# Layer-norm scaling multiply moved from VectorE to GpSimd in the node passes, with stores one pair later and the initial fill held behind the setup loads

A Trainium2 kernel in raw Bass, reviewed for correctness before it was run.

## The reference

~~~python
import numpy as np
import jax
import jax.numpy as jnp
def _softmax(x, axis=-1):
    return jax.nn.softmax(x, axis=axis)
def _gelu(x):
    return jax.nn.gelu(x, approximate=True)
def _silu(x):
    return jax.nn.silu(x)
def _sigmoid(x):
    return jax.nn.sigmoid(x)
def _layernorm(x, axis=-1, eps=1e-05):
    m = jnp.mean(x, axis=axis, keepdims=True)
    v = jnp.var(x, axis=axis, keepdims=True)
    return (x - m) / jnp.sqrt(v + eps)
def _scatter_add(tgt, idx, src, axis=0):
    return tgt.at[idx].add(src)
def _segment_sum(src, seg, n):
    return jax.ops.segment_sum(src, seg, n)
kernel_name = 'mk_gnn_resnorm_d4_gnn_r64_986ae4'
def setup_inputs(seed: int=0):
    np.random.seed(seed)
    _w = jnp.asarray
    def _rec_inputs():
        import jax
        import jax.numpy as jnp
        _gk = jax.random.key(seed)
        x = -0.0005121 + 1.001 * jax.random.normal(jax.random.fold_in(_gk, 1), (100000, 64), jnp.float32)
        src = jax.random.randint(jax.random.fold_in(_gk, 2), (50000,), 0, 100000, jnp.int32)
        dst = jnp.minimum((100000 * jax.random.uniform(jax.random.fold_in(_gk, 3), (50000,)) ** 2.0).astype(jnp.int32), 99999)
        _o = jnp.argsort(dst, stable=True)
        src = src[_o]
        dst = dst[_o]
        edge_attr_8 = -0.000153872 + 1.00011 * jax.random.normal(jax.random.fold_in(_gk, 12), (50000, 8), jnp.float32)
        edge_type_8 = jax.random.randint(jax.random.fold_in(_gk, 13), (50000,), 0, 8, jnp.int32)
        edge_weight = 0.000937891 + 0.999965 * jax.random.normal(jax.random.fold_in(_gk, 14), (50000,), jnp.float32)
        return (x, src, dst, edge_attr_8, edge_type_8, edge_weight)
    x, src, dst, edge_attr_8, edge_type_8, edge_weight = _rec_inputs()
    def _L0_gnn_setup():
        import jax, jax.numpy as jnp
        import numpy as np
        N_NODES = 50000
        N_EDGES = 12500
        D_IN = 64
        D_H0 = 64
        D_H1 = 64
        N_RELS = 8
        N_BASES = 4
        def _rel_graph_conv(h, src, dst, etype, basis, coeff, loop_w, bias):
            W = jnp.einsum('rb,bio->rio', coeff, basis)
            XW = jnp.einsum('ni,rio->rno', h, W)
            m = XW[etype, src]
            agg = jax.ops.segment_sum(m, dst, num_segments=h.shape[0])
            return agg + h @ loop_w + bias
        key = jax.random.key(seed)
        ks = jax.random.split(key, 12)
        return {'x': jax.random.normal(ks[0], (N_NODES, D_IN), dtype=jnp.float32), 'src': jax.random.randint(ks[1], (N_EDGES,), 0, N_NODES, dtype=jnp.int64), 'dst': jax.random.randint(ks[2], (N_EDGES,), 0, N_NODES, dtype=jnp.int64), 'etype': jax.random.randint(ks[3], (N_EDGES,), 0, N_RELS, dtype=jnp.int64), 'basis1': jax.random.normal(ks[4], (N_BASES, D_IN, D_H0), dtype=jnp.float32) * 0.05, 'coeff1': jax.random.normal(ks[5], (N_RELS, N_BASES), dtype=jnp.float32), 'loop_w1': jax.random.normal(ks[6], (D_IN, D_H0), dtype=jnp.float32) * 0.05, 'bias1': jnp.zeros((D_H0,), dtype=jnp.float32), 'basis2': jax.random.normal(ks[7], (N_BASES, D_H0, D_H1), dtype=jnp.float32) * 0.05, 'coeff2': jax.random.normal(ks[8], (N_RELS, N_BASES), dtype=jnp.float32), 'loop_w2': jax.random.normal(ks[9], (D_H0, D_H1), dtype=jnp.float32) * 0.05, 'bias2': jnp.zeros((D_H1,), dtype=jnp.float32)}
    _L0_gnn_all = _L0_gnn_setup()
    _L0_gnn_in = {k: v for k, v in _L0_gnn_all.items() if k in ('basis1', 'coeff1', 'loop_w1', 'bias1', 'basis2', 'coeff2', 'loop_w2', 'bias2')}
    del _L0_gnn_all
    def _L1_gnn_setup():
        import jax, jax.numpy as jnp
        import numpy as np
        N_NODES = 20000
        N_EDGES = 15625
        C = 64
        H = 64
        N_BASIS = 8
        key = jax.random.key(seed)
        ks = jax.random.split(key, 10)
        def glorot(k, shape):
            fan_in, fan_out = (shape[0], shape[1])
            lim = np.sqrt(6.0 / (fan_in + fan_out)).astype(np.float32)
            return jax.random.uniform(k, shape, jnp.float32, -lim, lim)
        return {'p': jax.random.normal(ks[0], (N_NODES, C), jnp.float32), 'idx_i': jax.random.randint(ks[1], (N_EDGES,), 0, N_NODES), 'idx_j': jax.random.randint(ks[2], (N_EDGES,), 0, N_NODES), 'basis': jax.random.normal(ks[3], (N_EDGES, N_BASIS), jnp.float32), 'pp_W': glorot(ks[4], (C, C)), 'pp_b': jnp.zeros((C,), jnp.float32), 'pi_W1': glorot(ks[5], (2 * C, H)), 'pi_b1': jnp.zeros((H,), jnp.float32), 'pi_W2': glorot(ks[6], (H, H * N_BASIS)), 'ii_W': glorot(ks[7], (H, C)), 'ii_b': jnp.zeros((C,), jnp.float32)}
    _L1_gnn_all = _L1_gnn_setup()
    _L1_gnn_in = {k: v for k, v in _L1_gnn_all.items() if k in ('pp_W', 'pp_b', 'pi_W1', 'pi_b1', 'pi_W2', 'ii_W', 'ii_b')}
    del _L1_gnn_all
    def _L2_gnn_setup():
        import jax, jax.numpy as jnp
        import numpy as np
        N_NODES = 50000
        N_EDGES = 12500
        D = 64
        def _gnn_layer(nf, traj, src, dst, We, be, Wn, bn):
            ef = jnp.concatenate([nf[src], nf[dst], traj[:, None]], axis=-1)
            msg = jax.nn.leaky_relu(ef @ We.T + be, negative_slope=0.01)
            red = jax.ops.segment_sum(msg, dst, num_segments=nf.shape[0])
            h = jnp.concatenate([nf, red], axis=-1)
            return jax.nn.leaky_relu(h @ Wn.T + bn, negative_slope=0.01)
        key = jax.random.key(seed)
        ks = jax.random.split(key, 20)
        inp = {'nf': jax.random.normal(ks[0], (N_NODES, D), dtype=jnp.float32), 'traj': jax.random.normal(ks[1], (N_EDGES,), dtype=jnp.float32), 'src': jax.random.randint(ks[2], (N_EDGES,), 0, N_NODES), 'dst': jax.random.randint(ks[3], (N_EDGES,), 0, N_NODES)}
        s = 0.05
        for l in range(3):
            inp[f'We{l}'] = jax.random.normal(ks[4 + 4 * l], (D, 2 * D + 1), dtype=jnp.float32) * s
            inp[f'be{l}'] = jax.random.normal(ks[5 + 4 * l], (D,), dtype=jnp.float32) * s
            inp[f'Wn{l}'] = jax.random.normal(ks[6 + 4 * l], (D, 2 * D), dtype=jnp.float32) * s
            inp[f'bn{l}'] = jax.random.normal(ks[7 + 4 * l], (D,), dtype=jnp.float32) * s
        return inp
    _L2_gnn_all = _L2_gnn_setup()
    _L2_gnn_in = {k: v for k, v in _L2_gnn_all.items() if k in ('We0', 'be0', 'Wn0', 'bn0', 'We1', 'be1', 'Wn1', 'bn1', 'We2', 'be2', 'Wn2', 'bn2')}
    del _L2_gnn_all
    def _L3_gnn_setup():
        import jax, jax.numpy as jnp
        import numpy as np
        N_NODES = 100000
        N_EDGES = 50000
        N_RELS = 8
        F_IN = 64
        F_OUT = 64
        key = jax.random.key(seed)
        k1, k2, k3, k4, k5, k6 = jax.random.split(key, 6)
        X = jax.random.normal(k1, (N_NODES, F_IN), dtype=jnp.float32)
        W = jax.random.normal(k2, (N_RELS, F_IN, F_OUT), dtype=jnp.float32) * 0.1
        A = jax.random.uniform(k3, (N_EDGES,), dtype=jnp.float32)
        src = jax.random.randint(k4, (N_EDGES,), 0, N_NODES, dtype=jnp.int32)
        dst = jax.random.randint(k5, (N_EDGES,), 0, N_NODES, dtype=jnp.int32)
        etype = jax.random.randint(k6, (N_EDGES,), 0, N_RELS, dtype=jnp.int32)
        return {'X': X, 'W': W, 'A': A, 'src': src, 'dst': dst, 'etype': etype}
    _L3_gnn_all = _L3_gnn_setup()
    _L3_gnn_in = {k: v for k, v in _L3_gnn_all.items() if k in ('W',)}
    del _L3_gnn_all
    return {'x': x, 'src': src, 'dst': dst, 'edge_attr_8': edge_attr_8, 'edge_type_8': edge_type_8, 'edge_weight': edge_weight, 'L0_gnn_basis1': _L0_gnn_in['basis1'], 'L0_gnn_coeff1': _L0_gnn_in['coeff1'], 'L0_gnn_loop_w1': _L0_gnn_in['loop_w1'], 'L0_gnn_bias1': _L0_gnn_in['bias1'], 'L0_gnn_basis2': _L0_gnn_in['basis2'], 'L0_gnn_coeff2': _L0_gnn_in['coeff2'], 'L0_gnn_loop_w2': _L0_gnn_in['loop_w2'], 'L0_gnn_bias2': _L0_gnn_in['bias2'], 'L1_gnn_pp_W': _L1_gnn_in['pp_W'], 'L1_gnn_pp_b': _L1_gnn_in['pp_b'], 'L1_gnn_pi_W1': _L1_gnn_in['pi_W1'], 'L1_gnn_pi_b1': _L1_gnn_in['pi_b1'], 'L1_gnn_pi_W2': _L1_gnn_in['pi_W2'], 'L1_gnn_ii_W': _L1_gnn_in['ii_W'], 'L1_gnn_ii_b': _L1_gnn_in['ii_b'], 'L2_gnn_We0': _L2_gnn_in['We0'], 'L2_gnn_be0': _L2_gnn_in['be0'], 'L2_gnn_Wn0': _L2_gnn_in['Wn0'], 'L2_gnn_bn0': _L2_gnn_in['bn0'], 'L2_gnn_We1': _L2_gnn_in['We1'], 'L2_gnn_be1': _L2_gnn_in['be1'], 'L2_gnn_Wn1': _L2_gnn_in['Wn1'], 'L2_gnn_bn1': _L2_gnn_in['bn1'], 'L2_gnn_We2': _L2_gnn_in['We2'], 'L2_gnn_be2': _L2_gnn_in['be2'], 'L2_gnn_Wn2': _L2_gnn_in['Wn2'], 'L2_gnn_bn2': _L2_gnn_in['bn2'], 'L3_gnn_W': _L3_gnn_in['W']}
def reference(x, src, dst, edge_attr_8, edge_type_8, edge_weight, L0_gnn_basis1, L0_gnn_coeff1, L0_gnn_loop_w1, L0_gnn_bias1, L0_gnn_basis2, L0_gnn_coeff2, L0_gnn_loop_w2, L0_gnn_bias2, L1_gnn_pp_W, L1_gnn_pp_b, L1_gnn_pi_W1, L1_gnn_pi_b1, L1_gnn_pi_W2, L1_gnn_ii_W, L1_gnn_ii_b, L2_gnn_We0, L2_gnn_be0, L2_gnn_Wn0, L2_gnn_bn0, L2_gnn_We1, L2_gnn_be1, L2_gnn_Wn1, L2_gnn_bn1, L2_gnn_We2, L2_gnn_be2, L2_gnn_Wn2, L2_gnn_bn2, L3_gnn_W):
    import jax
    import jax.numpy as jnp
    def _L0_gnn_ref(x, src, dst, etype, basis1, coeff1, loop_w1, bias1, basis2, coeff2, loop_w2, bias2):
        import jax, jax.numpy as jnp
        import numpy as np
        N_NODES = 50000
        N_EDGES = 12500
        D_IN = 64
        D_H0 = 64
        D_H1 = 64
        N_RELS = 8
        N_BASES = 4
        def _rel_graph_conv(h, src, dst, etype, basis, coeff, loop_w, bias):
            W = jnp.einsum('rb,bio->rio', coeff, basis)
            XW = jnp.einsum('ni,rio->rno', h, W)
            m = XW[etype, src]
            agg = jax.ops.segment_sum(m, dst, num_segments=h.shape[0])
            return agg + h @ loop_w + bias
        h = _rel_graph_conv(x, src, dst, etype, basis1, coeff1, loop_w1, bias1)
        h = jax.nn.leaky_relu(h)
        h = _rel_graph_conv(h, src, dst, etype, basis2, coeff2, loop_w2, bias2)
        return h
    def _L1_gnn_ref(p, idx_i, idx_j, basis, pp_W, pp_b, pi_W1, pi_b1, pi_W2, ii_W, ii_b):
        import jax, jax.numpy as jnp
        import numpy as np
        N_NODES = 20000
        N_EDGES = 15625
        C = 64
        H = 64
        N_BASIS = 8
        p1 = jnp.tanh(p @ pp_W + pp_b)
        pair = jnp.concatenate([p1[idx_i], p1[idx_j]], axis=-1)
        h = pair @ pi_W1 + pi_b1
        h = (h @ pi_W2).reshape(-1, H, N_BASIS)
        i1 = jnp.einsum('ecb,eb->ec', h, basis)
        i2 = jnp.tanh(i1 @ ii_W + ii_b)
        return p.at[idx_i].add(i2)
    def _L2_gnn_ref(nf, traj, src, dst, We0, be0, Wn0, bn0, We1, be1, Wn1, bn1, We2, be2, Wn2, bn2):
        import jax, jax.numpy as jnp
        import numpy as np
        N_NODES = 50000
        N_EDGES = 12500
        D = 64
        def _gnn_layer(nf, traj, src, dst, We, be, Wn, bn):
            ef = jnp.concatenate([nf[src], nf[dst], traj[:, None]], axis=-1)
            msg = jax.nn.leaky_relu(ef @ We.T + be, negative_slope=0.01)
            red = jax.ops.segment_sum(msg, dst, num_segments=nf.shape[0])
            h = jnp.concatenate([nf, red], axis=-1)
            return jax.nn.leaky_relu(h @ Wn.T + bn, negative_slope=0.01)
        params = [(We0, be0, Wn0, bn0), (We1, be1, Wn1, bn1), (We2, be2, Wn2, bn2)]
        h = nf
        for We, be, Wn, bn in params:
            h = _gnn_layer(h, traj, src, dst, We, be, Wn, bn)
        return h
    def _L3_gnn_ref(X, W, A, src, dst, etype):
        import jax, jax.numpy as jnp
        import numpy as np
        N_NODES = 100000
        N_EDGES = 50000
        N_RELS = 8
        F_IN = 64
        F_OUT = 64
        XW = jnp.einsum('nf,rfo->rno', X, W)
        msg = XW[etype, src] * A[:, None]
        Y = jax.ops.segment_sum(msg, dst, num_segments=X.shape[0])
        return Y
    x = _layernorm(x + _L0_gnn_ref(x, src, dst, edge_type_8, L0_gnn_basis1, L0_gnn_coeff1, L0_gnn_loop_w1, L0_gnn_bias1, L0_gnn_basis2, L0_gnn_coeff2, L0_gnn_loop_w2, L0_gnn_bias2), axis=-1)
    x = _layernorm(x + _L1_gnn_ref(x, src, dst, edge_attr_8, L1_gnn_pp_W, L1_gnn_pp_b, L1_gnn_pi_W1, L1_gnn_pi_b1, L1_gnn_pi_W2, L1_gnn_ii_W, L1_gnn_ii_b), axis=-1)
    x = _layernorm(x + _L2_gnn_ref(x, edge_weight, src, dst, L2_gnn_We0, L2_gnn_be0, L2_gnn_Wn0, L2_gnn_bn0, L2_gnn_We1, L2_gnn_be1, L2_gnn_Wn1, L2_gnn_bn1, L2_gnn_We2, L2_gnn_be2, L2_gnn_Wn2, L2_gnn_bn2), axis=-1)
    x = _layernorm(x + _L3_gnn_ref(x, L3_gnn_W, edge_weight, src, dst, edge_type_8), axis=-1)
    return x
_drawn_inputs = setup_inputs
def setup_inputs(seed=0):
    import zlib
    import numpy as np
    out = dict(_drawn_inputs(seed))
    spreads = {'L0_gnn_bias1': (0.0, 0.1),
     'L0_gnn_bias2': (0.0, 0.1),
     'L1_gnn_pp_b': (0.0, 0.333),
     'L1_gnn_pi_b1': (0.0, 0.1),
     'L1_gnn_ii_b': (0.0, 0.1)}
    factors = {'L2_gnn_We0': 6.168,
     'L2_gnn_be0': 8.0,
     'L2_gnn_Wn0': 2.793,
     'L2_gnn_bn0': 8.0,
     'L2_gnn_We1': 4.859,
     'L2_gnn_be1': 27.195,
     'L2_gnn_bn1': 5.524,
     'L2_gnn_We2': 3.272,
     'L2_gnn_be2': 8.0}
    for name, (base, spread) in spreads.items():
        noise = np.random.default_rng([zlib.crc32(name.encode()), seed]).standard_normal(out[name].shape)
        drawn = base * np.exp(spread * noise) if base else spread * noise
        out[name] = jnp.asarray(drawn.astype(out[name].dtype))
    for name, factor in factors.items():
        out[name] = (out[name] * factor).astype(out[name].dtype)
    return out
~~~

## The kernel before

This version passed the check below.

Parts that the change does not touch are left out, as marked.

~~~python
from collections import namedtuple
from contextlib import ExitStack
import concourse.bass as bass
from concourse import mybir
F32 = mybir.dt.float32
BF16 = mybir.dt.bfloat16
I32 = mybir.dt.int32
ALU = mybir.AluOpType
ACT = mybir.ActivationFunctionType
AX = mybir.AxisListType
P = 128
D = 64
G = 4
W = G * P
K = 16
R = 8
NB = 4
SLOTS = 4
EPS = 1e-5
SLOPE = 0.01
SEED = 6
Group = namedtuple("Group", "n s i odd")
def build(nc, a, out):
    N = a["x"].shape[0]
    E = a["src"].shape[0]
    Q = -(-E // (2 * W)) * 2
    T = Q * G
    PF, PR = E // T, E % T
    PAD = 1 << 20
    assert N < PAD and W >= P
    CH = P * K
    FULL = N // CH
    TAILP = (N - FULL * CH) // K
    assert FULL * CH + TAILP * K == N
    CHUNKS = FULL + (TAILP > 0)
    PAIRS = -(-CHUNKS // 2)
    TB = -(-T // P)
    ctx = ExitStack()
    with ctx:
        def sb(name, shape, dt=F32):
            return ctx.enter_context(nc.sbuf_tensor(name, shape, dt))[tuple(slice(None) for _ in shape)]
        def ps(name, shape):
            return ctx.enter_context(nc.psum_tensor(name, shape, F32))[:, :]
        def dram(name, rows, cols=D):
            return nc.dram_tensor(name, [rows, cols], F32, kind="Internal").ap()
# ... lines 46 to 101 left out
        X = [sb(f"X{s}", [P, G, 2, D]) for s in range(2)]
# ... lines 103 to 106 left out
        XT = sb("XT", [P, W])
# ... lines 108 to 133 left out
        HK = K // 2
# ... lines 135 to 149 left out
        ps_dense = {"rel": spread[:, 2 * W:3 * W], "mlp": spread[:, 0:W]}
        def node(src, prep, outs, mat=None, shift=None, src2=None, add=False, tanh=False):
            return dict(kind="node", src=src, src2=src2, prep=prep, mat=mat, shift=shift, add=add, tanh=tanh, outs=outs)
        def edge(kind, table, to, by="dst", **more):
            for name in ("rank", "dense", "fill"):
                more.setdefault(name, None)
# ... lines 156 to 175 left out
        def sem(name):
            return ctx.enter_context(nc.semaphore(name))
# ... lines 178 to 180 left out
        counts = {}
        def counted(name, start=SEED):
            counts[name] = Count(name, start)
            return counts[name]
# ... lines 185 to 203 left out
        sp_past = sem("sp_past")
        def does_mm(q):
            return q["mat"] is not None
        for q in passes:
# ... lines 208 to 254 left out
        for _, x in spare_writes:
            x.total += 16
            x.at = [n + 16 for n in x.at]
        def item(name, i, n):
            return c[name].at[i] + n
        def end_of_pass(counter, i):
# ... lines 261 to 278 left out
        for t, w in ((bas1, a["L0_gnn_basis1"]), (bas2, a["L0_gnn_basis2"]), (w3, a["L3_gnn_W"])):
            for h in range(2):
                note(t[h * D:(h + 1) * D, :, :], w.rearrange("r i o -> i r o"))
        note(pib1, a["L1_gnn_pi_b1"].unsqueeze(1))
        note(piw1[:, :], a["L1_gnn_pi_W1"][:, :])
        note(piw2[:, :], a["L1_gnn_pi_W2"][:, :])
# ... lines 285 to 294 left out
        for t, s in ((key_in["dst"], a["dst"]), (key_in["src"], a["src"]), (typ_in, a["edge_type_8"]),
                     (weight, a["edge_weight"])):
            note(t[0:PF, :], s[0:PF * T].rearrange("(p t) -> p t", t=T))
            if PR:
                note(t[PF:PF + 1, 0:PR], s[PF * T:E].unsqueeze(0))
        note(attr[0:PF, :, :], a["edge_attr_8"][0:PF * T, :].rearrange("(p t) b -> p t b", t=T))
        if PR:
            note(attr[PF:PF + 1, 0:PR, :], a["edge_attr_8"][PF * T:E, :].unsqueeze(0))
        def chunk_rows(t, at, parts):
            if isinstance(at, int):
                return t[at * CH:at * CH + parts * K, :].rearrange("(p k) d -> p k d", k=K)
            return t[bass.ds(at * CH, CH), :].rearrange("(p k) d -> p k d", k=K)
        def behind(g, lag, count=Q):
            s = (g.s - lag) % 2
            back = (lag - g.s + s) // 2
            at = Group(g.n - lag, s, g.i - back, (g.odd + back) % 2)
            return None if isinstance(at.n, int) and not 0 <= at.n < count else at
        def steps(eng, lag, do, count=Q, alike=2 * FULL, body=2):
            peel = -(-lag // body) * body
            loops = (alike - peel) // body
            for n in range(peel):
                do(Group(n, n % 2, n // 2, n // 2 % 2))
            with eng.Fori(0, loops) as i:
                for s in range(body):
                    do(Group(i * body + peel + s, s % 2, i * (body // 2) + (peel + s) // 2, (peel + s) // 2 % 2))
            for n in range(peel + body * loops, count + lag):
                do(Group(n, n % 2, n // 2, n // 2 % 2))
        def pairs(eng, lag, do):
            steps(eng, lag, do, PAIRS, FULL // 2)
        def before(g, lag=0):
            g = behind(g, lag, PAIRS)
            if g is None:
                return []
            out = [(g.n * 2 + h, 2 * g.s + h, P, g.i) for h in range(2)]
            if isinstance(g.n, int):
                out = [(ch, s, P if ch < FULL else TAILP, i) for ch, s, _, i in out if ch < CHUNKS]
            return out
        def part_of(h):
            return TAILP if isinstance(h.i, int) and h.i == FULL else P
        @block.sync
        def _(sp):
            sp.wait_ge(cleared, 1)
            for dst, src in setup_loads:
                sp.dma_start(dst, src).then_inc(setup_in, 16)
            n = 0
            for j, name in enumerate(("dst", "src")):
                sp.wait_ge(rows_made, j + 1)
                for k in range(TB):
                    m = min(P, T - k * P)
                    sp.dma_start((rows_dst, rows_src)[j][k * P:k * P + m, :], rowblk[0:m, k, :]).then_inc(rows_out, 16)
                    n += 16
                sp.wait_ge(rows_out, n)
            for n, q in enumerate(passes):
                if n:
                    for s in range(2):
                        sp.wait_ge(scattered[s].sem, scattered[s].at[n])
                    sp.wait_ge(dense_added.sem, dense_added.at[n])
                if q["kind"] == "node":
                    last = {"none": "transposed", "leaky": "activated"}.get(q["prep"], "normed")
                    last = "completed" if q["add"] else last
                    def load(g, q=q, n=n, last=last):
                        for ch, s, parts, _ in before(g):
                            sp.wait_ge(c[last].sem, item(last, n, ch - SLOTS + 1))
                            sp.dma_start(in1[s][0:parts, :, :], chunk_rows(q["src"], ch, parts)
                                         ).then_inc(loaded[s].sem, 16)
                            if q["src2"] is not None:
                                sp.dma_start(in2[s][0:parts, :, :], chunk_rows(q["src2"], ch, parts)
                                             ).then_inc(loaded[s].sem, 16)
                    pairs(sp, 0, load)
                else:
                    table = rows_dst if q["by"] == "dst" else rows_src
# ... lines 366 to 368 left out
                    def load(g, q=q, n=n, table=table, tgt=tgt):
                        now, at, old = behind(g, 0), behind(g, q["rows"]), behind(g, q["behind"])
                        if now:
                            sp.wait_ge(c["x_used"].sem, item("x_used", n, now.n - 1))
                            sp.dma_start(gidx[now.s], ends[:, bass.ds(now.n, 1), :, :].rearrange("p a e t -> p (a e) t")
                                         ).then_inc(gidx_in[now.s].sem, 16)
                        if old:
                            if q["rank"] == "dst":
                                sp.wait_ge(c["target_made"].sem, item("target_made", n, old.n + 1))
                                sp.sem_inc(sp_past, 1)
                            sp.wait_ge(scattered[old.s].sem, scattered[old.s].at[n] + 16 * G * old.i)
                            sp.dma_start(sidx[old.s], tgt[:, bass.ds(old.n * G, G)]).then_inc(sidx_in[old.s].sem, 16)
                        if at:
                            sp.wait_ge(c["compared"].sem, item("compared", n, at.n - 1))
                            if q["rank"]:
                                sp.wait_ge(c["ranked"].sem, item("ranked", n, at.n - 1))
                            sp.dma_start(rows[at.s], table[bass.ds(at.n * G, G), :]
                                         .rearrange("t p -> (t p)").partition_broadcast(P)).then_inc(rows_in[at.s].sem, 16)
                            if q["rank"] == "src":
                                sp.dma_start(rows2[at.s], rows_src[bass.ds(at.n * G, G), :]
                                             .rearrange("t p -> (t p)").partition_broadcast(P)
                                             ).then_inc(rows2_in[at.s].sem, 16)
                        half = behind(g, 1)
                        if q["dense"] and half:
                            sp.wait_ge(c["dense_turned"].sem, item("dense_turned", n, half.n - 1))
                            m = part_of(half)
                            sp.dma_start(dense_x[half.s][0:m, :, :],
                                         chunk_rows(q["dense"]["src"], half.i, m)[:, half.s * HK:(half.s + 1) * HK, :]
                                         ).then_inc(dense_in[half.s].sem, 16)
                    steps(sp, q["behind"], load)
        @block.gpsimd
        def _(pool):
            nc.gpsimd.memset(ident[:, :], 0.0).then_inc(made, 1)
            nc.gpsimd.memset(ramp[:, :], 1.0).then_inc(made, 1)
            nc.gpsimd.memset(epst[:, :], EPS).then_inc(made, 1)
            nc.gpsimd.memset(zero[:, :, :], 0.0).then_inc(made, 1)
            pool.wait_ge(made, 4)
            nc.gpsimd.affine_select(out=ident[:, :], in_=ident[:, :], compare_op=ALU.not_equal, fill=1.0, base=0,
                                    pattern=[[-1, P]], channel_multiplier=1).then_inc(made, 1)
            nc.gpsimd.affine_select(out=ramp, in_=ramp, compare_op=ALU.is_gt, fill=0.0, base=W - P,
                                    pattern=[[-1, W]], channel_multiplier=1).then_inc(made, 1)
            nc.gpsimd.iota(spare, pattern=[[0, Q], [P, G]], base=N, channel_multiplier=1).then_inc(made, 1)
            for t, x in spare_writes:
                pool.dma_start(t[N:N + W, :].rearrange("(p k) d -> p k d", k=G), zero[:, :, :]).then_inc(x.sem, 16)
            for n, q in enumerate(passes):
                if q["kind"] == "node":
                    ready = {"o1": "normed" if not does_mm(q) else "doubled" if q["tanh"] else
                             "completed" if q["add"] else "biased",
                             "o2": "tanhed" if q["tanh"] else "normed"}
                    buf = {"o1": o1, "o2": o2}
                    def store(g, q=q, n=n, ready=ready, buf=buf):
                        for ch, s, parts, _ in before(g):
                            for t, o in q["outs"]:
                                pool.wait_ge(c[ready[o]].sem, item(ready[o], n, ch + 1))
                                pool.sem_inc(pool_past, 1)
                                pool.dma_start(chunk_rows(t, ch, parts), buf[o][s][0:parts, :, :]
                                               ).then_inc(stored[s].sem, 16)
                    pairs(pool, 0, store)
                else:
                    for s in range(SLOTS):
                        pool.wait_ge(stored[s].sem, stored[s].at[n])
                    if n:
                        for s in range(2):
                            pool.wait_ge(scattered[s].sem, scattered[s].at[n])
                        pool.wait_ge(dense_added.sem, dense_added.at[n])
                    if q["dense"]:
                        pool.wait_ge(filled.sem, filled.at[n])
                    ends_of = 1 if q["kind"] == "rel" else 2
                    def gather(g, part, q=q, n=n, ends_of=ends_of):
                        if part == 0:
                            pool.wait_ge(c["x_used"].sem, item("x_used", n, g.n - 1))
                            pool.sem_inc(pool_past, 1)
                            pool.wait_ge(gidx_in[g.s].sem, gidx_in[g.s].at[n] + 16 * (g.i + 1))
                            pool.sem_inc(pool_past, 1)
                        for j in range(G * ends_of // 2):
                            k, e = divmod(part * G * ends_of // 2 + j, ends_of)
                            pool.indirect_dma_start(
                                out=X[g.s][:, k, e, :] if ends_of == 2 else X1[g.s][:, k, :], out_offset=None,
                                in_=q["table"][0:N, :],
                                in_offset=bass.IndirectOffsetOnAxis(ap=gidx[g.s][:, e, k:k + 1], axis=0),
                            ).then_inc(gathered[g.s].sem, 16)
                    def add_dense(g, q=q, n=n):
                        pool.wait_ge(c["dense_done"].sem, item("dense_done", n, 2 * g.i + 2))
                        pool.sem_inc(pool_past, 1)
                        last = behind(g, q["behind"] - 3)
                        pool.wait_ge(scattered[last.s].sem, scattered[last.s].at[n] + 16 * G * (last.i + 1))
                        pool.sem_inc(pool_past, 1)
                        m = part_of(g)
                        pool.dma_start(chunk_rows(q["to"], g.i, m), dense_out[g.odd][0:m, :, :], accum_op=ALU.add
                                       ).then_inc(dense_added.sem, 16)
                    def scatter(g, q=q, n=n):
                        pool.wait_ge(c["sum_moved"].sem, item("sum_moved", n, g.n + 1))
                        pool.sem_inc(pool_past, 1)
                        pool.wait_ge(sidx_in[g.s].sem, sidx_in[g.s].at[n] + 16 * (g.i + 1))
                        pool.sem_inc(pool_past, 1)
                        pool.wait_ge(scattered[1 - g.s].sem, scattered[1 - g.s].at[n] + 16 * G * (g.i + g.s))
                        pool.sem_inc(pool_past, 1)
                        if q["dense"]:
                            chunks = g.i + (g.s + q["behind"] - 3) // 2
                            pool.wait_ge(dense_added.sem, dense_added.at[n] + 16 * chunks)
                            pool.sem_inc(pool_past, 1)
                        for k in range(G):
                            pool.indirect_dma_start(
                                out=q["to"], out_offset=bass.IndirectOffsetOnAxis(ap=sidx[g.s][:, k:k + 1], axis=0),
                                in_=sums[g.s][:, k, :], in_offset=None, compute_op=ALU.add,
                            ).then_inc(scattered[g.s].sem, 16)
                    def fetch_and_add(g, q=q):
                        if behind(g, 0):
                            gather(g, 0)
                        if q["dense"] and g.s and behind(g, 4):
                            add_dense(behind(g, 4))
                        if behind(g, 0):
                            gather(g, 1)
                        if behind(g, q["behind"]):
                            scatter(behind(g, q["behind"]))
                    steps(pool, 4 if q["dense"] else q["behind"], fetch_and_add, body=4 if q["dense"] else 2)
            for s in range(SLOTS):
                pool.wait_ge(stored[s].sem, stored[s].total)
        by_dve = ["dense_done", "dense_activated", "activated", "added", "summed", "averaged", "centered", "sq_summed", "inverted", "normed",
                  "biased", "completed", "compared", "weighted", "reduced", "msg_biased", "rest_made", "parts_made",
                  "msg_moved", "edge_term", "edge_biased", "hid_summed", "ranked", "flagged", "gap_taken", "target_made"]
        by_act = ["dense_moved", "squared", "rooted", "doubled", "moved", "tanhed", "pair_moved", "hid_moved", "msg_made",
                  "high_made", "mid_made", "sumT_moved", "sum_moved"]
        by_pe = ["dense_turned", "dense_made", "transposed", "multiplied", "pair_transposed", "hid_ready", "terms_ready", "sumT_ready",
                 "sum_ready", "x_used"]
        def bc_d(t):
            return t.unsqueeze(2).to_broadcast([P, t.shape[1], D])
        def bc_k(t, k):
            return t.unsqueeze(1).to_broadcast([P, k, D])
        @block.vector
        def _(dve):
            vec = nc.vector
            for name in by_dve:
                dve.sem_inc(c[name].sem, SEED)
            done = [0]
            def link(ins):
                done[0] += 1
                ins.then_inc(step, 1)
                dve.wait_ge(step, done[0])
            for t in [loop1, loop2, ppw, *wna, weight, *sums, *X, *in1, *in2]:
                link(vec.memset(t[:], 0.0))
            link(vec.memset(attr[:, :, :], 0.0))
            for t in (*key_in.values(), typ_in):
                link(vec.memset(t[:, :], PAD))
            dve.sem_inc(cleared, 1)
            dve.wait_ge(setup_in, 16 * len(setup_loads))
            dve.wait_ge(made, 7)
            for e, name in enumerate(("src", "dst")):
                link(vec.tensor_copy(key[name][:, :], key_in[name][:, :]))
                link(vec.scalar_tensor_tensor(out=ends[:, :, e, :], in0=key[name].rearrange("p (q t) -> p q t", t=G),
                                              scalar=float(N), in1=key[name].rearrange("p (q t) -> p q t", t=G),
                                              op0=ALU.is_lt, op1=ALU.mult))
                link(vec.tensor_tensor(gap[name], spare, key[name], ALU.subtract))
            link(vec.tensor_scalar(pad, key["dst"], float(N), None, ALU.is_ge))
# ... lines 523 to 525 left out
            for cf, coef in ((cf1, coef1), (cf2, coef2)):
                for b in range(NB):
                    link(vec.tensor_scalar(coef[:, :, b], coef3[:, :, 0], cf[:, 0, b:b + 1], None, ALU.mult))
                    for r in range(1, R):
                        link(vec.scalar_tensor_tensor(out=coef[:, :, b], in0=coef3[:, :, r], scalar=cf[:, r, b:b + 1],
                                                      in1=coef[:, :, b], op0=ALU.mult, op1=ALU.add))
            link(vec.tensor_tensor(coef3[:, :, :], coef3[:, :, :], weight.unsqueeze(2).to_broadcast([P, T, R]),
                                   ALU.mult))
            for b in range(R):
                link(vec.tensor_copy(piw2b[:, b, :], piw2.rearrange("f (c b) -> f c b", b=R)[:, :, b]))
            for l in range(3):
                link(vec.tensor_copy(wet_in[:, l, :], we_in[l][:, 2 * D:2 * D + 1].to_broadcast([D, P])))
            dve.sem_inc(weights_in, 1)
            dve.wait_ge(product, 1)
            for l in range(3):
# ... lines 541 to 548 left out
            link(vec.tensor_copy(piw2t[:, :, :].rearrange("p b d -> p (b d)"), mm[0][0:D, 0:W]))
            dve.sem_inc(turned, 1)
            dve.wait_ge(product, 4)
            link(vec.tensor_copy(fold.rearrange("p b d -> p (b d)"), mm[1][0:D, 0:R * D]))
# ... lines 553 to 561 left out
            for n, q in enumerate(passes):
                def after(name, cnt_, n=n):
                    dve.wait_ge(c[name].sem, item(name, n, cnt_))
                def sig(ins, name):
                    ins.then_inc(c[name].sem, 1)
                if q["kind"] == "node":
# ... lines 568 to 573 left out
                    def chunks(g, q=q, n=n, prep=prep, n_in=n_in):
                        group = before(g)
                        def arrived(s, i):
                            dve.wait_ge(loaded[s].sem, loaded[s].at[n] + 16 * n_in * (i + 1))
                        def free(s, i):
                            dve.wait_ge(stored[s].sem, stored[s].at[n] + 16 * len(q["outs"]) * i)
                        if prep in ("leaky", "leaky add norm"):
                            for ch, s, _, i in group:
                                arrived(s, i)
                                if does_mm(q):
                                    after("transposed", ch - 1)
                                sig(vec.scalar_tensor_tensor(out=v[s % 2][:, :, :], in0=in1[s][:, :, :], scalar=SLOPE,
                                                             in1=in1[s][:, :, :], op0=ALU.mult, op1=ALU.max),
                                    "activated")
                        if prep == "leaky add norm":
                            for ch, s, _, i in group:
                                after("activated", ch + 1)
                                sig(vec.tensor_tensor(in1[s][:, :, :], v[s % 2][:, :, :], in2[s][:, :, :], ALU.add),
                                    "added")
                        if "norm" in prep:
                            for ch, s, _, i in group:
                                if prep == "norm":
                                    arrived(s, i)
                                else:
                                    after("added", ch + 1)
                                sig(vec.tensor_reduce(stat[s][:, 0, :], in1[s][:, :, :], AX.X, ALU.add), "summed")
                            for ch, s, _, i in group:
                                after("summed", ch + 1)
                                sig(vec.tensor_scalar(stat[s][:, 1, :], stat[s][:, 0, :], -1.0 / D, None, ALU.mult),
                                    "averaged")
                            for ch, s, _, i in group:
                                after("averaged", ch + 1)
                                sig(vec.tensor_tensor(in1[s][:, :, :], in1[s][:, :, :], bc_d(stat[s][:, 1, :]),
                                                      ALU.add), "centered")
                            for ch, s, _, i in group:
                                after("squared", ch + 1)
                                sig(vec.tensor_reduce(stat[s][:, 2, :],
                                                      sq[s % 2].rearrange("p (k d) -> p k d", d=D), AX.X, ALU.add),
                                    "sq_summed")
                        if does_mm(q):
                            for ch, s, _, i in before(g, 1):
                                after("multiplied", ch + 1)
                                free(s, i)
                                to = o2[s] if q["tanh"] else o1[s]
                                sig(vec.tensor_tensor(to[:, :, :],
                                                      mm[s % 2].rearrange("p (k d) -> p k d", d=D),
                                                      bc_k(bias[q["shift"]][:, :], K), ALU.add), "biased")
                        if q["add"]:
                            for ch, s, _, i in before(g, 1):
                                after("biased", ch + 1)
                                sig(vec.tensor_tensor(o1[s][:, :, :], o1[s][:, :, :], in2[s][:, :, :], ALU.add),
                                    "completed")
                        if "norm" in prep:
                            for ch, s, _, i in group:
                                after("rooted", ch + 1)
                                sig(vec.reciprocal(stat[s][:, 4, :], stat[s][:, 3, :]), "inverted")
                            for ch, s, _, i in group:
                                after("inverted", ch + 1)
                                if q["tanh"]:
                                    to = v[s % 2]
                                    after("transposed", ch - 1)
                                    after("doubled", ch - 1)
                                else:
                                    to = o2[s] if does_mm(q) else o1[s]
                                    free(s, i)
                                sig(vec.tensor_tensor(to[:, :, :], in1[s][:, :, :], bc_d(stat[s][:, 4, :]), ALU.mult),
                                    "normed")
                    pairs(dve, 1 if does_mm(q) else 0, chunks)
                else:
                    for s in range(SLOTS):
                        dve.wait_ge(stored[s].sem, stored[s].at[n])
                    ends_of = 1 if q["kind"] == "rel" else 2
                    tok = key[q["by"]]
                    matrix = same if q["kind"] == "mlp" else same_b
                    def compare(g, tok=tok, q=q, matrix=matrix):
                        dve.wait_ge(rows_in[g.s].sem, rows_in[g.s].at[n] + 16 * (g.i + 1))
                        after("sumT_ready" if q["kind"] == "mlp" else "sum_ready", g.n - 1)
                        for k in range(G):
                            last = vec.tensor_scalar(matrix[g.s][:, k, :], rows[g.s],
                                                     tok[:, bass.ds(g.n * G + k, 1)], None, ALU.is_equal)
                        sig(last, "compared")
                    def activate(g, q=q, ends_of=ends_of):
                        if q["act"]:
                            dve.wait_ge(gathered[g.s].sem, gathered[g.s].at[n] + 16 * G * ends_of * (g.i + 1))
                            x = X[g.s] if ends_of == 2 else X1[g.s]
                            sig(vec.scalar_tensor_tensor(out=x, in0=x, scalar=SLOPE, in1=x, op0=ALU.mult, op1=ALU.max),
                                "activated")
                    def rank(g, q=q):
                        name = q["rank"]
# ... lines 663 to 665 left out
                        for k in range(G):
                            m = (k + 1) * P
                            last = vec.scalar_tensor_tensor(
                                out=same[g.s][:, k, 0:m], in0=row[:, 0:m], scalar=key[name][:, bass.ds(g.n * G + k, 1)],
                                in1=ramp[:, W - m:W], op0=ALU.is_equal, op1=ALU.mult,
                                accum_out=cnt[g.s][:, 0, k:k + 1])
                        sig(last, "ranked")
# ... lines 673 to 677 left out
                    def take_gap(g, q=q):
                        name, at = q["rank"], bass.ds(g.n * G, G)
                        after("flagged", g.n + 1)
                        sig(vec.tensor_tensor(cnt[g.s][:, 1, :], cnt[g.s][:, 0, :], gap[name][:, at], ALU.mult),
                            "gap_taken")
                    def make_target(g, q=q):
# ... lines 684 to 687 left out
                    def weigh(g, q=q):
                        m = q["terms"]
                        after("reduced", g.n)
                        for h in range(2):
                            after("terms_ready", 2 * g.n + h + 1)
                            cf = q["coef"][:, bass.ds(g.n * G, G), :].rearrange("p (j h) r -> p h j r", h=2)[:, h, :, :]
                            cf = cf.unsqueeze(3).to_broadcast([P, 2, m, D])
                            sig(vec.tensor_tensor(
                                terms.rearrange("p (j h) c -> p h j c", h=2)[:, h, :, 0:m * D]
# ... lines 697 to 781 left out
                    def mlp(g, q=q):
                        if not behind(g, 0):
                            finish(g)
                            return
                        activate(g)
                        compare(g)
                        after("msg_moved", g.n)
                        sig(vec.tensor_tensor(hid, bc_k(wet[q["layer"]], G), bc_d(weight[:, bass.ds(g.n * G, G)]),
                                              ALU.mult), "edge_term")
                        after("edge_term", g.n + 1)
                        sig(vec.tensor_tensor(hid, hid, bc_k(bias[f"L2_gnn_be{q['layer']}"], G), ALU.add),
                            "edge_biased")
                        finish(g)
                        after("hid_ready", g.n + 1)
                        after("edge_biased", g.n + 1)
                        sig(vec.tensor_tensor(hid, hid, ps_hid.rearrange("p (k d) -> p k d", d=D), ALU.add),
                            "hid_summed")
                        after("hid_summed", g.n + 1)
                        after("sumT_ready", g.n)
                        sig(vec.scalar_tensor_tensor(out=msg, in0=hid, scalar=SLOPE, in1=hid, op0=ALU.mult,
                                                     op1=ALU.max), "msg_moved")
                    kind, do = q["kind"], {"rel": rel, "pair": pair, "mlp": mlp}
                    steps(dve, 3 if q["dense"] or kind != "mlp" else 0, both, body=4 if q["dense"] else 2)
        @block.scalar
        def _(act):
            sc = nc.scalar
            for name in by_act:
                act.sem_inc(c[name].sem, SEED)
            act.wait_ge(cleared, 1)
            act.dma_start(base1[0:FULL * CH, :].rearrange("(c p k) d -> p c (k d)", p=P, k=K),
                          nothing.rearrange("p k d -> p (k d)").unsqueeze(1).to_broadcast([P, FULL, K * D])
                          ).then_inc(filled.sem, 16)
            act.dma_start(chunk_rows(base1, FULL, TAILP), nothing[0:TAILP, :, :]).then_inc(filled.sem, 16)
            act.wait_ge(setup_done, 1)
            for n, q in enumerate(passes):
                def after(name, cnt_, n=n):
                    act.wait_ge(c[name].sem, item(name, n, cnt_))
                def sig(ins, name):
                    ins.then_inc(c[name].sem, 1)
                if q["kind"] == "node":
                    def chunks(g, q=q, n=n):
                        if "norm" in q["prep"]:
                            for ch, s, _, i in before(g):
                                after("centered", ch + 1)
                                after("sq_summed", ch - 1)
                                sig(sc.activation(sq[s % 2].rearrange("p (k d) -> p k d", d=D), in1[s], ACT.Square),
                                    "squared")
                            for ch, s, _, i in before(g):
                                after("sq_summed", ch + 1)
                                sig(sc.activation(stat[s][:, 3, :], stat[s][:, 2, :], ACT.Sqrt, bias=epst,
                                                  scale=1.0 / D), "rooted")
                        if q["tanh"]:
                            for ch, s, _, i in before(g, 1):
                                after("biased", ch + 1)
                                sig(sc.activation(o2[s], o2[s], ACT.Tanh), "tanhed")
                            for ch, s, _, i in before(g):
                                after("normed", ch + 1)
                                act.wait_ge(stored[s].sem, stored[s].at[n] + 32 * i)
                                sig(sc.mul(o1[s], v[s % 2], 2.0), "doubled")
                        if does_mm(q):
                            for ch, s, _, i in before(g):
                                after("transposed", ch + 1)
                                after("multiplied", ch - 1)
                                sig(sc.copy(vT[s % 2], tp[s % 2]), "moved")
                    pairs(act, 1 if q["tanh"] else 0, chunks)
                else:
                    def move_pair(g, q=q):
# ... lines 849 to 872 left out
                    def move_sums(g):
                        after("sum_ready", g.n + 1)
                        act.wait_ge(scattered[g.s].sem, scattered[g.s].at[n] + 16 * G * g.i)
                        sig(sc.copy(sums[g.s].rearrange("p k d -> p (k d)"), ps_sum), "sum_moved")
                    def rel(g):
# ... lines 878 to 918 left out
        def _(pe):
# ... lines 920 to 949 left out
            for n, q in enumerate(passes):
                def after(name, cnt_, n=n):
                    pe.wait_ge(c[name].sem, item(name, n, cnt_))
                def sig(ins, name):
                    ins.then_inc(c[name].sem, 1)
# ... lines 955 to 1095 left out
_INS = ["x", "src", "dst", "edge_attr_8", "edge_type_8", "edge_weight",
# ... lines 1097 to 1101 left out
def kernel(**inputs):
# ... lines 1103 to 1107 left out
    for name in _INS:
        v = np.ascontiguousarray(inputs[name])
        arrays["in_" + name] = v
        aps[name] = nc.dram_tensor("in_" + name, v.shape, mybir.dt.from_np(v.dtype), kind="ExternalInput").ap()
    shape = inputs["x"].shape
    out = nc.dram_tensor("out_x", shape, mybir.dt.float32, kind="ExternalOutput").ap()
# ... lines 1114 to 1116 left out
~~~

## The change

The change takes the last step of the layer norm, centred rows times the reciprocal deviation, off VectorE and gives it to the otherwise lightly loaded GpSimd queue. GpSimd normalises pair g and then stores pair g-1, so that a store need not hold back the next normalisation. The `normed` semaphore is now seeded and raised by GpSimd. ScalarE's fill of `base1` also waits for the setup loads, so that those get the DMA engines first.

~~~diff
--- before.py
+++ after.py
@@ -330,8 +330,12 @@
                 out = [(ch, s, P if ch < FULL else TAILP, i) for ch, s, _, i in out if ch < CHUNKS]
             return out
         def part_of(h):
             return TAILP if isinstance(h.i, int) and h.i == FULL else P
+        def bc_d(t):
+            return t.unsqueeze(2).to_broadcast([P, t.shape[1], D])
+        def bc_k(t, k):
+            return t.unsqueeze(1).to_broadcast([P, k, D])
         @block.sync
         def _(sp):
             sp.wait_ge(cleared, 1)
             for dst, src in setup_loads:
@@ -401,8 +405,9 @@
             nc.gpsimd.memset(ident[:, :], 0.0).then_inc(made, 1)
             nc.gpsimd.memset(ramp[:, :], 1.0).then_inc(made, 1)
             nc.gpsimd.memset(epst[:, :], EPS).then_inc(made, 1)
             nc.gpsimd.memset(zero[:, :, :], 0.0).then_inc(made, 1)
+            pool.sem_inc(c["normed"].sem, SEED)
             pool.wait_ge(made, 4)
             nc.gpsimd.affine_select(out=ident[:, :], in_=ident[:, :], compare_op=ALU.not_equal, fill=1.0, base=0,
                                     pattern=[[-1, P]], channel_multiplier=1).then_inc(made, 1)
             nc.gpsimd.affine_select(out=ramp, in_=ramp, compare_op=ALU.is_gt, fill=0.0, base=W - P,
@@ -415,16 +420,31 @@
                     ready = {"o1": "normed" if not does_mm(q) else "doubled" if q["tanh"] else
                              "completed" if q["add"] else "biased",
                              "o2": "tanhed" if q["tanh"] else "normed"}
                     buf = {"o1": o1, "o2": o2}
-                    def store(g, q=q, n=n, ready=ready, buf=buf):
-                        for ch, s, parts, _ in before(g):
+                    def norm_and_store(g, q=q, n=n, ready=ready, buf=buf):
+                        for ch, s, _, i in before(g):
+                            pool.wait_ge(c["inverted"].sem, item("inverted", n, ch + 1))
+                            pool.sem_inc(pool_past, 1)
+                            if q["tanh"]:
+                                to = v[s % 2]
+                                pool.wait_ge(c["transposed"].sem, item("transposed", n, ch - 1))
+                                pool.sem_inc(pool_past, 1)
+                                pool.wait_ge(c["doubled"].sem, item("doubled", n, ch - 1))
+                                pool.sem_inc(pool_past, 1)
+                            else:
+                                to = o2[s] if does_mm(q) else o1[s]
+                                pool.wait_ge(stored[s].sem, stored[s].at[n] + 16 * len(q["outs"]) * i)
+                                pool.sem_inc(pool_past, 1)
+                            nc.gpsimd.tensor_tensor(to[:, :, :], in1[s][:, :, :], bc_d(stat[s][:, 4, :]), ALU.mult
+                                                    ).then_inc(c["normed"].sem, 1)
+                        for ch, s, parts, _ in before(g, 1):
                             for t, o in q["outs"]:
                                 pool.wait_ge(c[ready[o]].sem, item(ready[o], n, ch + 1))
                                 pool.sem_inc(pool_past, 1)
                                 pool.dma_start(chunk_rows(t, ch, parts), buf[o][s][0:parts, :, :]
                                                ).then_inc(stored[s].sem, 16)
-                    pairs(pool, 0, store)
+                    pairs(pool, 1, norm_and_store)
                 else:
                     for s in range(SLOTS):
                         pool.wait_ge(stored[s].sem, stored[s].at[n])
                     if n:
@@ -483,19 +503,15 @@
                             scatter(behind(g, q["behind"]))
                     steps(pool, 4 if q["dense"] else q["behind"], fetch_and_add, body=4 if q["dense"] else 2)
             for s in range(SLOTS):
                 pool.wait_ge(stored[s].sem, stored[s].total)
-        by_dve = ["dense_done", "dense_activated", "activated", "added", "summed", "averaged", "centered", "sq_summed", "inverted", "normed",
+        by_dve = ["dense_done", "dense_activated", "activated", "added", "summed", "averaged", "centered", "sq_summed", "inverted",
                   "biased", "completed", "compared", "weighted", "reduced", "msg_biased", "rest_made", "parts_made",
                   "msg_moved", "edge_term", "edge_biased", "hid_summed", "ranked", "flagged", "gap_taken", "target_made"]
         by_act = ["dense_moved", "squared", "rooted", "doubled", "moved", "tanhed", "pair_moved", "hid_moved", "msg_made",
                   "high_made", "mid_made", "sumT_moved", "sum_moved"]
         by_pe = ["dense_turned", "dense_made", "transposed", "multiplied", "pair_transposed", "hid_ready", "terms_ready", "sumT_ready",
                  "sum_ready", "x_used"]
-        def bc_d(t):
-            return t.unsqueeze(2).to_broadcast([P, t.shape[1], D])
-        def bc_k(t, k):
-            return t.unsqueeze(1).to_broadcast([P, k, D])
         @block.vector
         def _(dve):
             vec = nc.vector
             for name in by_dve:
@@ -626,19 +642,8 @@
                         if "norm" in prep:
                             for ch, s, _, i in group:
                                 after("rooted", ch + 1)
                                 sig(vec.reciprocal(stat[s][:, 4, :], stat[s][:, 3, :]), "inverted")
-                            for ch, s, _, i in group:
-                                after("inverted", ch + 1)
-                                if q["tanh"]:
-                                    to = v[s % 2]
-                                    after("transposed", ch - 1)
-                                    after("doubled", ch - 1)
-                                else:
-                                    to = o2[s] if does_mm(q) else o1[s]
-                                    free(s, i)
-                                sig(vec.tensor_tensor(to[:, :, :], in1[s][:, :, :], bc_d(stat[s][:, 4, :]), ALU.mult),
-                                    "normed")
                     pairs(dve, 1 if does_mm(q) else 0, chunks)
                 else:
                     for s in range(SLOTS):
                         dve.wait_ge(stored[s].sem, stored[s].at[n])
@@ -807,8 +812,9 @@
             sc = nc.scalar
             for name in by_act:
                 act.sem_inc(c[name].sem, SEED)
             act.wait_ge(cleared, 1)
+            act.wait_ge(setup_in, 16 * len(setup_loads))
             act.dma_start(base1[0:FULL * CH, :].rearrange("(c p k) d -> p c (k d)", p=P, k=K),
                           nothing.rearrange("p k d -> p (k d)").unsqueeze(1).to_broadcast([P, FULL, K * D])
                           ).then_inc(filled.sem, 16)
             act.dma_start(chunk_rows(base1, FULL, TAILP), nothing[0:TAILP, :, :]).then_inc(filled.sem, 16)
~~~

## The check

The check is the build for the chip, then a run in the instruction-level simulator with its race detector on. The run must end, and the outputs must be finite and agree with the reference within bounds. The ways it can end:

A. it passes
B. a data race: two accesses to the same memory (SBUF, PSUM or DRAM) that nothing orders, a PSUM bank conflict among them
C. a semaphore race: a wait that different increments can meet, or an increment or clear that is not ordered with a wait and can change what the wait sees
D. deadlock or hang: instructions wait on each other for ever, whether the build finds the cycle, the simulator stops, or the run times out
E. NaN or inf turns up in an output or on the way
F. wrong values: finite, but they differ from the reference by more than the check allows
G. a read of memory that was never written or still holds another tile's data, or an access out of bounds
H. the build refuses the kernel: no space, an operand or instruction that the hardware rules do not allow, or a check of the builder such as low-precision accumulation
I. the chip stops the program with an error

## The review, before the run

**Least trusted place: no test on `prep`.** VectorE's multiply sat under `if "norm" in prep:`. In `norm_and_store` it runs for every node pass. A "none" or "leaky" node pass would make GpSimd wait for an `inverted` count that nobody raises, which is a hang.

The pass list is not shown, so this must be inferred:
- The `base1` fill with `filled.at[n]` suggests that the first relational layer takes its dense product inside the edge pass.
- `ps_dense` has an "mlp" entry, and `dense_activated` covers leaky inputs. `steps(dve, 3 if q["dense"] or kind != "mlp" else 0, ...)` allows mlp passes both with and without dense work.
- So the old "none" and "leaky" node passes look folded away, and their table entries look like leftovers.
- The open case is a "leaky" pass with `add=True` for the second relational layer. The `fill` option could replace it, but no visible line proves that.

**Trip counts.** N = 100000 gives FULL = 48, TAILP = 106, CHUNKS = 49 and PAIRS = 25. With lag 1, `steps` peels 2 trips, loops 11 times over 2, then runs n = 24 and 25. At n = 25 `before(g)` is empty, and `before(g, 1)` gives chunk 48 alone in slot 0. Each chunk is normalised once and stored once per output.

**`normed` counts.** GpSimd seeds 6 and adds one per chunk. The name leaves `by_dve`, so it is not seeded twice. The lowest visible first wait is SP's `ch - SLOTS + 1`, or at-3, which the seed meets.

**Reads by the multiply.** `in1[s]` and `stat[s][:, 4, :]` are covered by the wait on `inverted`. That count follows rooted, sq_summed, squared and centered through semaphores.

**Reuse of `in1` and `stat`.** SP reloads slot s only after `normed` of ch-4, and VectorE waits on `loaded` before touching the slot. The next reciprocal into `stat[s][:, 4, :]` is therefore behind GpSimd's read, without VectorE's deleted wait on `inverted`. The same chain orders ScalarE's next write of `stat[s][:, 3, :]`.

**Writes by the multiply.**
- Tanh pass: `v[s % 2]` waits for `transposed` and `doubled` at ch-1, which covers chunk ch-2, the last user.
- Other passes: `o1[s]` or `o2[s]` waits for `16 * len(q["outs"]) * i`. When pair g is normalised, pairs through g-2 have been issued to store. That includes ch-4, the only earlier chunk needed in that slot, and the wait is for its full total.
- PE's read of `o2` precedes `biased`, which GpSimd waited for before that store.

**Deadlock, tanh pass.**
1. `inverted` of g follows `biased` of g-1 on VectorE. That needs `multiplied` of g-1 and the stores of g-3.
2. Those stores were issued in GpSimd step g-2.
3. `doubled` of g-1 needs `normed` of g-1 and the stores of g-3, both earlier.
4. Storing g-1 needs `tanhed` of g-1, which ScalarE issues before it waits for `normed` of g.

No cycle appears. The matmul pass without tanh is simpler, and the final norm pass has only the four-slot loop.

**Pass boundaries.** The first multiply follows loads that SP issued after `scattered` and `dense_added`, so edge-pass buffers are quiet even if they alias. VectorE enters an edge pass only after `stored[s].at[n]`, which implies every `normed`.

**Semaphores.** The waits on `stored` count whole stores, and every increment of `normed` comes from the Pool queue. ScalarE's new wait uses the same full `setup_in` total as VectorE's. SP's loads need only `cleared`, so that wait cannot close a loop.

**Operand rules and numerics.** The operands are fp32 in SBUF, [128, 16, 64], with a zero-step broadcast and no PSUM. The Trainium skill's GPSIMD Engine Reference lists `tensor_tensor` as an ordinary, slower operation there. The arithmetic is the same multiply. `bc_d` is now defined before the GpSimd block. For the tail, the store writes only 106 partitions.

**Left open.** `nothing` is defined out of view. If it aliases another tile, the later fill reads it longer, but no ordering edge was removed.

Chances: A 80%, B 5%, C 2%, D 8%, E 1%, F 1%, G 1%, H 1%, I 1%.

Forecast: A.

## The result

The version passed the check.

## Which parts matter

Each of these was run through the same check:

- the change without its part at lines 405 to 405 (from `pool.wait_ge(made, 4)`) of the kernel before: deadlocked ("DeadlockException: Deadlock detected! / simulate(): machine quiescent with 17 timeline(s) still parked — deadlock: /   core 0 I-11144: parked on SemWait { wait: SyncWait { sync_type: semaphore, id: 138, ant_name: Some("normed"), wait_mode: sem_ge_reg, wait_value: None, wait_reg: Some("PE_tmp_11140") }, receive_overhead_ns: 12 }")
- the change without its part at lines 419 to 426 (from `def store(g, q=q, n=n, ready=ready, buf=buf):`) of the kernel before: deadlocked ("DeadlockException: Deadlock detected! / simulate(): machine quiescent with 7 timeline(s) still parked — deadlock: /   core 0 I-10791: parked on SemWait { wait: SyncWait { sync_type: semaphore, id: 138, ant_name: Some("normed"), wait_mode: sem_ge_reg, wait_value: None, wait_reg: Some("PE_tmp_10787") }, receive_overhead_ns: 12 }")
- the change without its part at lines 630 to 811 (from `for ch, s, _, i in group:`) of the kernel before: failed with a data race ("RaceCondition: Single-core race (core 0) / WRITE(v0) without proper synchronization with prior op WRITE(v0) which is DVE instruction #3875, but this WRITE is only synchronized with DVE instructions through #3873. / Prior Instruction I-6997 : DVE TensorTensor wait:S[doubled]>=5 out=[dt.float32@v0_set:[[1024, 128], [1, 1024]]] in=[dt.float32@in1_0_set:[[1024, 128], [1, 1024]], dt.float32@stat0_set+64:[[80, 128], [1, 16], [0, 64]]] op=AluOpType.mult  update:S[normed]++1")

## Why

The multiply changed engine, and everything attached to it moved with it: the `normed` seed, the `normed` increment, and the waits before the write. The run ended with matching outputs and no reported race.

**The seed.** `pool.sem_inc(c["normed"].sem, SEED)` replaces the entry deleted from `by_dve`. Waits count from 6: with `at` = 6, SP's first load gate is `item(last, n, ch - SLOTS + 1)` = 3. With this line left out, the run deadlocked and one printed waiter was parked on `normed`, with a register named for PE. By the code, in a pass whose `last` is "normed", SP's gate comes before the load, VectorE's `inverted` after the load, and GpSimd's multiply after `inverted`. SP then waits for a count that only the later multiply can raise. The message does not say whether SP is among the 17.

**Who raises `normed`.** With the old `store` kept and the VectorE multiply gone, nobody raises it. That run also deadlocked on `normed`. The seed alone admits only the first four loads (gates 3 to 6).

**One writer only.** With the VectorE multiply left in (a part that also holds ScalarE's new `setup_in` wait), the run failed with a write/write race on `v0`. The prior instruction waits for `doubled` at 5, which is 6 + ch - 1 for chunk 0, and raises `normed`. The later write was ordered only through DVE #3873, before #3875. So the deletion, or the part that contains it, is needed.

**Reads by the multiply.** `pool.wait_ge(c["inverted"].sem, item("inverted", n, ch + 1))` puts the reciprocal and the centring before it. The race message prints the same operands for the old instruction: `stat0_set+64:[[80, 128], [1, 16], [0, 64]]`, which is `stat[s][:, 4, :]` broadcast over 64 columns.

**Reuse of `in1` and `stat`.** Where `last` is "normed", SP reloads a slot only after the multiply four chunks earlier. In an `add` pass, `last = "completed" if q["add"] else last` gates the reload instead. `completed` follows `biased` and `multiplied`, and PE must consume the normalised chunk before that. PE's lines are left out, but both deadlocks show a PE-named wait on `normed`.

**Output slots and the lag.** A slot is reused two pairs later. In a pass without tanh, normalising pair g waits for the stores of pair g-2, which GpSimd issued one step earlier, as `before(g, 1)`. A lag of 2 would place that store behind the wait in the same GpSimd step, so the queue would wait for itself from pair 2 on (not run). The tanh pass writes `v[s % 2]` instead and waits for `transposed` and `doubled` through chunk ch-2.

**Trip counts.** There are 49 chunks in 25 pairs. Lag 1 gives 2 peeled trips, 11 loop bodies of 2, then trips 24 and 25. Trip 25 normalises nothing and stores chunk 48. Keeping `pairs(pool, 0, ...)` with the late store would leave trip 25 out, so that chunk would not be stored, and its unpeeled first loop trip would address pair -1 (not run).

**The missing `prep` test.** GpSimd normalises in every node pass. A node pass without "norm" would have no `inverted` to wait for. As the run ended, no such pass blocked it. The pass list itself is not printed.

**Not settled.** No run removes ScalarE's `setup_in` wait alone, so its need is unknown. The speed of either version is not shown.

## On a chip

The simulator pass does not show that the move saves time: the Trainium skill's page "SBUF — State Buffer" says that a VectorE instruction with two SBUF inputs contends with a GpSimd instruction that reads SBUF, and that the second to start blocks in full. The multiply reads SBUF on GpSimd and may overlap VectorE's two-input work on other chunks, so the gain would have to be measured; nothing shown measures it.

## The review in hindsight

The forecast of A was right. What decided it was the slot arithmetic ("pairs through g-2 have been issued to store"), the 26-trip count, and the seed check ("at-3, which the seed meets"). The run without the seed supports the last.

One step was stated without its second branch: "SP reloads slot s only after `normed` of ch-4". The line `last = "completed" if q["add"] else last` shows another gate in `add` passes, if the unprinted pass list has any. There the order runs from `completed` back through `biased`, `multiplied` and PE's use of the normalised chunk. The conclusion holds, but the review did not close that branch.

The worry about the dropped `prep` test was fair and answered only by inference from names; the finished run answers it.

## What to carry to other kernels

When an instruction moves to another engine, move its semaphore seed, its increment and its buffer waits together, and delete the old copy. Here the runs without the seed or the new producer deadlocked, and the run with the part containing the old copy's deletion left out raced. Check each later overwrite of the operands for an order behind the new engine's read, in every branch that selects the gate.
